# GpSimd stream: result gathers paced by tensor-engine progress, combine split and interleaved with the bf16 splitting of attention parts

A Trainium2 kernel in raw Bass, reviewed for correctness before it was run.

## The reference

~~~python
import numpy as np
import jax
import jax.numpy as jnp
def _softmax(x, axis=-1):
    return jax.nn.softmax(x, axis=axis)
def _gelu(x):
    return jax.nn.gelu(x, approximate=True)
def _silu(x):
    return jax.nn.silu(x)
def _sigmoid(x):
    return jax.nn.sigmoid(x)
def _layernorm(x, axis=-1, eps=1e-05):
    m = jnp.mean(x, axis=axis, keepdims=True)
    v = jnp.var(x, axis=axis, keepdims=True)
    return (x - m) / jnp.sqrt(v + eps)
def _scatter_add(tgt, idx, src, axis=0):
    return tgt.at[idx].add(src)
def _segment_sum(src, seg, n):
    return jax.ops.segment_sum(src, seg, n)
kernel_name = 'mk_macaron_d1_jaxref_r8_b0f5b7'
def setup_inputs(seed: int=0):
    np.random.seed(seed)
    _w = jnp.asarray
    def _L0_attn_setup():
        import jax, jax.numpy as jnp
        import numpy as np
        import math
        B, T, C, H = (2, 256, 128, 16)
        key = jax.random.key(seed)
        ks = jax.random.split(key, 5)
        s = 0.02
        return {'x': jax.random.normal(ks[0], (B, T, C), dtype=jnp.float32), 'W_attn': jax.random.normal(ks[1], (C, 3 * C), dtype=jnp.float32) * s, 'b_attn': jnp.zeros((3 * C,), dtype=jnp.float32), 'W_proj': jax.random.normal(ks[2], (C, C), dtype=jnp.float32) * s, 'b_proj': jnp.zeros((C,), dtype=jnp.float32)}
    _L0_attn_in = _L0_attn_setup()
    def _L0_ffn_setup():
        import jax, jax.numpy as jnp
        import numpy as np
        B, S, H = (1, 128, 128)
        E = 128
        NEXP = 16
        TOPK = 2
        ALPHA = 1.702
        LIMIT = 7.0
        def _moe_forward(x, Wg, bg, Wgu, bgu, Wd, bd):
            b, s, h = x.shape
            xt = x.reshape(-1, h)
            logits = xt @ Wg.T + bg
            top_vals, top_idx = jax.lax.top_k(logits, TOPK)
            rw = jax.nn.softmax(top_vals.astype(jnp.float32), axis=-1).astype(xt.dtype)
            onehot = jax.nn.one_hot(top_idx, NEXP, dtype=xt.dtype)
            cw = jnp.einsum('tk,tke->te', rw, onehot)
            gu = jnp.einsum('th,ehf->tef', xt, Wgu) + bgu[None]
            gate = gu[..., ::2]
            up = gu[..., 1::2]
            gate = jnp.minimum(gate, LIMIT)
            up = jnp.clip(up, -LIMIT, LIMIT)
            glu = gate * jax.nn.sigmoid(gate * ALPHA)
            gated = (up + 1.0) * glu
            out_e = jnp.einsum('tef,efh->teh', gated, Wd) + bd[None]
            out = jnp.einsum('teh,te->th', out_e, cw)
            return out.reshape(b, s, h)
        key = jax.random.key(seed)
        ks = jax.random.split(key, 8)
        hidden_states = jax.random.normal(ks[0], (B, S, H), dtype=jnp.float32)
        Wg = jax.random.normal(ks[1], (NEXP, H), dtype=jnp.float32) / np.sqrt(H)
        bg = jax.random.normal(ks[2], (NEXP,), dtype=jnp.float32) * 0.01
        Wgu = jax.random.normal(ks[3], (NEXP, H, 2 * E), dtype=jnp.float32) / np.sqrt(H)
        bgu = jax.random.normal(ks[4], (NEXP, 2 * E), dtype=jnp.float32) * 0.01
        Wd = jax.random.normal(ks[5], (NEXP, E, H), dtype=jnp.float32) / np.sqrt(E)
        bd = jax.random.normal(ks[6], (NEXP, H), dtype=jnp.float32) * 0.01
        return {'hidden_states': hidden_states, 'Wg': Wg, 'bg': bg, 'Wgu': Wgu, 'bgu': bgu, 'Wd': Wd, 'bd': bd}
    _L0_ffn_in = _L0_ffn_setup()
    _d = {'L0_attn_x': _L0_attn_in['x'], 'L0_attn_W_attn': _L0_attn_in['W_attn'], 'L0_attn_b_attn': _L0_attn_in['b_attn'], 'L0_attn_W_proj': _L0_attn_in['W_proj'], 'L0_attn_b_proj': _L0_attn_in['b_proj'], 'L0_ffn_Wg': _L0_ffn_in['Wg'], 'L0_ffn_bg': _L0_ffn_in['bg'], 'L0_ffn_Wgu': _L0_ffn_in['Wgu'], 'L0_ffn_bgu': _L0_ffn_in['bgu'], 'L0_ffn_Wd': _L0_ffn_in['Wd'], 'L0_ffn_bd': _L0_ffn_in['bd']}
    _x0 = _d['L0_attn_x']
    _d['L0_attn_x'] = jax.random.normal(jax.random.fold_in(jax.random.key(seed), 1), (16, 256, 128), dtype=_x0.dtype)
    del _x0
    return _d
def reference(L0_attn_x, L0_attn_W_attn, L0_attn_b_attn, L0_attn_W_proj, L0_attn_b_proj, L0_ffn_Wg, L0_ffn_bg, L0_ffn_Wgu, L0_ffn_bgu, L0_ffn_Wd, L0_ffn_bd):
    def _L0_attn_ref(x, W_attn, b_attn, W_proj, b_proj):
        import jax, jax.numpy as jnp
        import numpy as np
        import math
        B, T, C, H = (2, 256, 128, 16)
        Bx, Tx, Cx = x.shape
        hd = Cx // H
        qkv = x @ W_attn + b_attn
        q, k, v = jnp.split(qkv, 3, axis=-1)
        q = q.reshape(Bx, Tx, H, hd).transpose(0, 2, 1, 3)
        k = k.reshape(Bx, Tx, H, hd).transpose(0, 2, 1, 3)
        v = v.reshape(Bx, Tx, H, hd).transpose(0, 2, 1, 3)
        scale = 1.0 / math.sqrt(hd)
        att = jnp.einsum('bhqd,bhkd->bhqk', q, k) * scale
        causal = jnp.tril(jnp.ones((Tx, Tx), dtype=bool))
        att = jnp.where(causal[None, None, :, :], att, -jnp.inf)
        att = jax.nn.softmax(att, axis=-1)
        y = jnp.einsum('bhqk,bhkd->bhqd', att, v)
        y = y.transpose(0, 2, 1, 3).reshape(Bx, Tx, Cx)
        return y @ W_proj + b_proj
    def _L0_ffn_ref(hidden_states, Wg, bg, Wgu, bgu, Wd, bd):
        import jax, jax.numpy as jnp
        import numpy as np
        B, S, H = (1, 128, 128)
        E = 128
        NEXP = 16
        TOPK = 2
        ALPHA = 1.702
        LIMIT = 7.0
        def _moe_forward(x, Wg, bg, Wgu, bgu, Wd, bd):
            b, s, h = x.shape
            xt = x.reshape(-1, h)
            logits = xt @ Wg.T + bg
            top_vals, top_idx = jax.lax.top_k(logits, TOPK)
            rw = jax.nn.softmax(top_vals.astype(jnp.float32), axis=-1).astype(xt.dtype)
            onehot = jax.nn.one_hot(top_idx, NEXP, dtype=xt.dtype)
            cw = jnp.einsum('tk,tke->te', rw, onehot)
            gu = jnp.einsum('th,ehf->tef', xt, Wgu) + bgu[None]
            gate = gu[..., ::2]
            up = gu[..., 1::2]
            gate = jnp.minimum(gate, LIMIT)
            up = jnp.clip(up, -LIMIT, LIMIT)
            glu = gate * jax.nn.sigmoid(gate * ALPHA)
            gated = (up + 1.0) * glu
            out_e = jnp.einsum('tef,efh->teh', gated, Wd) + bd[None]
            out = jnp.einsum('teh,te->th', out_e, cw)
            return out.reshape(b, s, h)
        return _moe_forward(hidden_states, Wg, bg, Wgu, bgu, Wd, bd)
    x = L0_attn_x
    x = x + 0.5 * _L0_ffn_ref(_layernorm(x, axis=-1), L0_ffn_Wg, L0_ffn_bg, L0_ffn_Wgu, L0_ffn_bgu, L0_ffn_Wd, L0_ffn_bd)
    x = x + _L0_attn_ref(_layernorm(x, axis=-1), L0_attn_W_attn, L0_attn_b_attn, L0_attn_W_proj, L0_attn_b_proj)
    x = x + 0.5 * _L0_ffn_ref(_layernorm(x, axis=-1), L0_ffn_Wg, L0_ffn_bg, L0_ffn_Wgu, L0_ffn_bgu, L0_ffn_Wd, L0_ffn_bd)
    return x
_drawn_inputs = setup_inputs
def setup_inputs(seed=0):
    import zlib
    import numpy as np
    out = dict(_drawn_inputs(seed))
    spreads = {'L0_attn_b_attn': (0.0, 0.1), 'L0_attn_b_proj': (0.0, 0.1)}
    factors = {'L0_attn_W_attn': 3.327, 'L0_ffn_bgu': 3.824, 'L0_ffn_bd': 4.164}
    for name, (base, spread) in spreads.items():
        noise = np.random.default_rng([zlib.crc32(name.encode()), seed]).standard_normal(out[name].shape)
        drawn = base * np.exp(spread * noise) if base else spread * noise
        out[name] = jnp.asarray(drawn.astype(out[name].dtype))
    for name, factor in factors.items():
        out[name] = (out[name] * factor).astype(out[name].dtype)
    return out
~~~

## The kernel before

This version passed the check below.

Parts that the change does not touch are left out, as marked.

~~~python
from contextlib import ExitStack
import numpy as np
import concourse.bass as bass
from concourse import mybir
F32 = mybir.dt.float32
F32R = mybir.dt.float32r
BF16 = mybir.dt.bfloat16
I32 = mybir.dt.int32
U32 = mybir.dt.uint32
ALU = mybir.AluOpType
ACT = mybir.ActivationFunctionType
AX = mybir.AxisListType
P = 128
B, T, C = 16, 256, 128
N = B * T
NT = N // P
QUAD = 4
NQ = NT // QUAD
GROUPS = ((0, 1), (1, 2), (2, 4), (4, 8))
MERGED = NQ - 2
E, TOPK, F = 16, 2, 128
SIDES = 2
QSIDE = NQ // SIDES
TSIDE = NT // SIDES
REGION = N // SIDES + P
TILES = TSIDE * TOPK + E
TABW = 2 * TILES
LAST = C - 1
UNROLL = 8
DUOS = UNROLL // 2
TURNS = TILES // UNROLL
PAIRS = TILES // 2
ALPHA, LIMIT, EPS = 1.702, 7.0, 1e-5
ROUND = 1.5 * 2.0 ** 23
EW = 2 * F + C
WB = EW + C
NEG = -1e30
NEG_BELOW = 1e8
H, D = 16, 8
SCALE = D ** -0.5
GRP = 4
QT = T // P
HALF = P // 2
PARTS = HALF // D
QUARTER = P // 4
MAXP = 2
SLOTS = 4
UNITS = SLOTS * GRP
TURNS_A = B // SLOTS
K_ID, K_TRI = 0, 128
K_E, K_BASE, K_ROW, K_ROW128 = 256, 272, 304, 305
K_U = 306
K_Z, K_MQ, K_MK = 338, 466, 594
K_SEL = 722
K_EW = K_SEL + GRP * P
K_W = K_EW + E
# ... lines 57 to 93 left out
def build_block(nc, x, w_g, g_last, w_gu, up_last, w_d, b_d, attn_last, b_proj, w_attn, w_proj, konst, out):
    ctx = ExitStack()
    with ctx:
        def sb(name, shape, dt=F32):
            return ctx.enter_context(nc.sbuf_tensor(name, shape, dt))
        def sem(name):
            return ctx.enter_context(nc.semaphore(name))
        banks = ctx.enter_context(nc.psum_tensor("banks", [P, 8, 512], F32))
        bank = [banks[:, i, :] for i in range(8)]
        rows_dram = nc.dram_tensor("rows_by_expert", (P + SIDES * E * REGION, C), F32, kind="Internal").ap()
        stack_dram = [[nc.dram_tensor(f"{n}_by_part{i}", (P, PARTS, QUAD * P), BF16, kind="Internal").ap() for i in range(2)] for n in "qk"]
        results_dram = [nc.dram_tensor(f"results_by_tile{g}", (TILES * P, C), F32, kind="Internal").ap() for g in range(SIDES)]
        xs = sb("x_resident", [P, QT + NT, C])
        xr = xs[:, QT:, :]
        kc = sb("konst_sb", [P, K_W])
        ident = kc[:, K_ID:K_ID + P]
# ... lines 110 to 121 left out
        VW = 6 * 2 * D
# ... lines 123 to 144 left out
        tilepos = sb("tilepos", [P, NT * TOPK], I32)
        wts = sb("wts", [P, TOPK, NT])
        cnt = sb("cnt", [E, P])
        cntr = sb("cntr", [E, P])
# ... lines 149 to 175 left out
        xaT = xnT[:, 1, :]
        parts = [sb(f"{n}_parts", [P, 3, QUAD * P], BF16) for n in "qk"]
        rest = [sb(f"{n}_rest", [P, QUAD * P]) for n in "qk"]
        stack = [sb(f"{n}_stack", [P, SLOTS // 2, H // 2, QUAD * P], BF16) for n in "qk"]
        mraw = sb("mraw", [P, 2, QT, GRP])
# ... lines 181 to 190 left out
        gu_last = by_token[:, 0:E * 2 * F]
        wg_last = rest[0][:, 0:E]
        w_in_last = rest[0][:, E:E + 3 * C]
        a_yg = sb("yg", [P, QUAD * TOPK, C])
        last_row = rest[0].rearrange("p (n c) -> p n c", c=C)
        def merged(f, q):
            return f == 1 and q < MERGED
        def rows_of(f, q):
            at = NT * C + q * QUAD * C if f == 0 else SLOTS * QT * GRP * VW + 3 * GRP * P + q * QUAD * C
# ... lines 200 to 202 left out
        def before(q):
            return q + q // QSIDE
        def xnT_of(f, q):
            return xT.rearrange("p a c -> p (a c)") if merged(f, q) else xnT[:, q % 2, :]
# ... lines 207 to 210 left out
        def router_step(s, unit_of_first):
            q, odd = divmod(s - unit_of_first, 2)
            return q if not odd and 0 <= q < MERGED else None
        def read_until(s):
            return sum(2 * q + first <= s for q in range(MERGED) for first in (3, 5))
        last_results = by_token.rearrange("p (n c) -> p n c", c=C)
        s_const = sem("s_const")
        s_wexp = sem("s_wexp")
# ... lines 219 to 249 left out
        s_w = sem("s_w")
        s_y = sem("s_y")
        s_ysb = [sem(f"s_ysb{k}") for k in range(DUOS)]
        s_store = [sem(f"s_store{k}") for k in range(DUOS)]
        s_got = [sem(f"s_got{i}") for i in range(NQ)]
        s_comb = sem("s_comb")
        s_out = sem("s_out")
        s_watt = sem("s_watt")
        s_asetup = sem("s_asetup")
        s_read = sem("s_read")
        a_comb = sem("a_comb")
        a_half = sem("a_half")
        a_mid = sem("a_mid")
        a_got = sem("a_got")
        a_veps = sem("a_veps")
        a_rstd = sem("a_rstd")
# ... lines 266 to 269 left out
        a_high = [sem(f"a_{n}_high") for n in "qk"]
        a_rest = [sem(f"a_{n}_rest") for n in "qk"]
        a_low = [sem(f"a_{n}_low") for n in "qk"]
        a_spread = [sem(f"a_{n}_spread") for n in "qk"]
        a_v = sem("a_v")
# ... lines 275 to 280 left out
        a_mT = sem("a_mT")
        a_st = sem("a_st")
        a_exp = sem("a_exp")
        a_pv = sem("a_pv")
# ... lines 285 to 298 left out
        def stack_pair(sp, turn, half):
# ... lines 300 to 302 left out
            for which in range(2):
                sp.wait_ge(a_low[which], x + 1)
                if which == 0 and not first:
                    sp.wait_ge(a_st, scored)
                src, dst = parts[which], stack_dram[which][half]
                if which == 0:
                    for a in range(2):
                        sp.dma_start(dst[:, 3 * a:3 * a + 3, :], src[:, a:a + 1, :].to_broadcast([P, 3, QUAD * P])).then_inc(a_spread[0], 16)
                    sp.dma_start(dst[:, 6:8, :], src[:, 2:3, :].to_broadcast([P, 2, QUAD * P])).then_inc(a_spread[0], 16)
                else:
                    for a in range(2):
# ... lines 314 to 324 left out
        def _(sp):
            sp.dma_start(xr[:, 0:QUAD, :], x_t[:, 0:QUAD, :]).then_inc(s_x[0], 16)
            sp.dma_start(kc[:, :], konst).then_inc(s_const, 16)
            sp.dma_start(wg[:, :], w_g).then_inc(s_const, 16)
            sp.dma_start(wg_last[:, :], g_last.partition_broadcast(P)).then_inc(s_const, 16)
            for q in range(1, NQ):
                sp.dma_start(xr[:, QUAD * q:QUAD * q + QUAD, :], x_t[:, QUAD * q:QUAD * q + QUAD, :]).then_inc(s_x[q], 16)
            sp.dma_start(bias_in[:, :], b_proj).then_inc(s_bias3, 16)
            w_of_expert = w_all.rearrange("p (e w) -> p e w", e=E)
# ... lines 334 to 341 left out
            sp.dma_start(rows_dram[0:SIDES * E * REGION, :].rearrange("(r w) c -> w r c", w=REGION)[0:P, :, :],
                         zeros[:, :].unsqueeze(1).to_broadcast([P, SIDES * E, C])).then_inc(s_zero, 16)
            sp.wait_ge(s_setup, 3)
            for r, part in enumerate((bias_hi, bias_mid, bias_lo)):
# ... lines 346 to 350 left out
                    sp.dma_start(tab[0:1, g, k * TILES:(k + 1) * TILES], tabc[0:TILES, k:k + 1]).then_inc(s_tab, 16)
                sp.wait_ge(s_tab, 32 * (p + 1))
            def load(p, t, k, rows):
                beyond_first(sp, s_xTp, p * PAIRS + (t * DUOS + (k + 1 - DUOS)))
                for i in range(2):
                    u = 2 * k + i
                    sp.dma_start(xt[:, u, :], rows_dram[bass.ds(rows[k % 2 * 2 + i], P), :]).then_inc(s_xt[u], 16)
            def load_turn(p, t):
                for k in range(DUOS):
                    if k % 2 == 0:
                        rows = registers(nc, sp, tab[0:1, p % SIDES, bass.ds(t * UNROLL + (TILES + 2 * k), 4)], SIDES * E * REGION)
                    load(p, t, k, rows)
            def experts(p):
                load_turn(p, 1)
                with sp.Fori(2, TURNS) as t:
                    load_turn(p, t)
            for f in range(2):
                first, second = 2 * f, 2 * f + 1
                if f == 1:
                    stack_rest(sp)
                table_of(first)
                if f == 0:
                    sp.wait_ge(s_zero, 16)
                sp.wait_ge(s_scat[0], 16 * TOPK * TSIDE * (f + 1))
                load_turn(first, 0)
                table_of(second)
                experts(first)
                sp.wait_ge(s_scat[1], 16 * TOPK * TSIDE * (f + 1))
                load_turn(second, 0)
                experts(second)
                if f == 0:
                    stack_pair(sp, 0, 0)
            for q in range(NQ):
                sp.wait_ge(s_comb, q + 1)
                sp.dma_start(out_t[:, QUAD * q:QUAD * q + QUAD, :], xr[:, QUAD * q:QUAD * q + QUAD, :]).then_inc(s_out, 16)
            sp.wait_ge(s_out, 16 * NQ)
        @block.gpsimd
        def _(pool):
            nc.gpsimd.memset(zeros[:, :], 0.0).then_inc(s_pool, 1)
            nc.gpsimd.memset(neghalf[:, :], -0.5).then_inc(s_pool, 1)
            pool.wait_ge(s_pool, 2)
            def stored(p):
                for k in range(DUOS):
                    pool.wait_ge(s_store[k], 16 * TURNS * (p + 1))
                pool.wait_ge(s_tilepos, p + 1)
            def gather(q, to, done):
                for j in range(QUAD * TOPK):
                    c = q * QUAD * TOPK + j
                    pool.indirect_dma_start(
                        out=to[:, j, :], out_offset=None,
                        in_=results_dram[q // QSIDE], in_offset=bass.IndirectOffsetOnAxis(ap=tilepos[:, c:c + 1], axis=0)).then_inc(done, 16)
            def gather_pair(x):
                if x % QSIDE == 0:
                    stored(x // QSIDE)
                if x > 0:
                    pool.wait_ge(a_comb, x)
                gather(x, a_yg, a_got)
            def combine(x):
                pool.wait_ge(a_got, (x + 1) * (16 * QUAD * TOPK))
                of_token = a_yg.rearrange("p (n k) c -> p n k c", k=TOPK)
                mine = xr[:, x * QUAD:(x + 1) * QUAD, :]
                nc.gpsimd.tensor_tensor(of_token, of_token, wts[:, :, x * QUAD:(x + 1) * QUAD].rearrange("p k n -> p n k").unsqueeze(3).to_broadcast([P, QUAD, TOPK, C]),
                                        ALU.mult).then_inc(a_half, 1)
                pool.wait_ge(a_half, 2 * x + 1)
                nc.gpsimd.tensor_tensor(mine, mine, of_token[:, :, 0, :], ALU.add).then_inc(a_half, 1)
                pool.wait_ge(a_half, 2 * x + 2)
                nc.gpsimd.tensor_tensor(mine, mine, of_token[:, :, 1, :], ALU.add).then_inc(a_comb, 1)
            def root_of_pair(x):
                pool.wait_ge(a_veps, x + 1)
                nc.gpsimd.tensor_tensor(a_rs[:, :], a_ve[:, :], neghalf[:, 0:QUAD], ALU.pow).then_inc(a_rstd, 1)
            def parts_of_pair(x):
                for which in range(2):
                    pool.wait_ge(a_rest[which], x + 1)
                    nc.gpsimd.tensor_copy(parts[which][:, 1, :], rest[which][:, :]).then_inc(a_mid, 1)
                    pool.wait_ge(a_mid, x * 2 + (which - 1))
                    nc.gpsimd.tensor_tensor(parts[which][:, 2, :], rest[which][:, :], parts[which][:, 1, :],
                                            ALU.subtract).then_inc(a_low[which], 1)
            for f in range(2):
                def root(group, lo, hi):
                    pool.wait_ge(s_veps, f * len(GROUPS) + group + 1)
                    ts = slice(lo * QUAD, hi * QUAD)
                    nc.gpsimd.tensor_tensor(rstd[:, ts], veps[:, ts], neghalf[:, ts], ALU.pow).then_inc(s_rstd, 1)
                def scatter(q):
                    pool.wait_ge(s_pos, f * NQ + q + 1)
                    for i in range(QUAD):
                        for k in range(TOPK):
                            c = (QUAD * q + i) * TOPK + k
                            pool.indirect_dma_start(
                                out=rows_dram, out_offset=bass.IndirectOffsetOnAxis(ap=posi[:, c:c + 1], axis=0),
                                in_=rows_of(f, q)[:, i, :], in_offset=None).then_inc(s_scat[q // QSIDE], 16)
                if f == 0:
                    for group, (lo, hi) in enumerate(GROUPS[:-1]):
                        root(group, lo, hi)
                    scatter(0)
                    root(len(GROUPS) - 1, *GROUPS[-1])
                    for q in range(1, NQ):
                        scatter(q)
                    pool.wait_ge(s_fixed, 4)
                    nc.gpsimd.memset(vz[:, :, :], 0.0).then_inc(s_pool, 1)
                    pool.wait_ge(s_pool, 3)
                    nc.gpsimd.memset(vz_pairs[:, :, 0:3:2, D:2 * D], 1.0).then_inc(s_vz, 1)
                    gather_pair(0)
                    combine(0)
                    root_of_pair(0)
                    gather_pair(1)
                    combine(1)
                    root_of_pair(1)
                    gather_pair(2)
                    combine(2)
                    for x in range(1, B // 2):
                        parts_of_pair(x)
                        if x + 1 < B // 2:
                            root_of_pair(x + 1)
                        if x + 2 < B // 2:
                            gather_pair(x + 2)
                            combine(x + 2)
                else:
                    for group in range(MERGED // 2):
                        root(group, 2 * group, 2 * group + 2)
                    for q in range(MERGED - 1):
                        scatter(q)
                    root(MERGED // 2, MERGED, NQ)
                    for q in range(MERGED - 1, NQ):
                        scatter(q)
                    for q in range(NQ):
                        if q % QSIDE == 0:
                            stored(SIDES + q // QSIDE)
                        gather(q, last_results[:, q * QUAD * TOPK:(q + 1) * QUAD * TOPK, :], s_got[q])
        def attention_scalar(act, router):
            def evac_xT(x, at=7):
                act.wait_ge(a_Tp, x + 1)
                nc.scalar.activation(xaT[:, :], bank[at][:, :], ACT.Identity).then_inc(a_xT, 1)
            def high(which, x, at=7):
                act.wait_ge(a_made[which], x + 1)
                beyond_first(act, a_spread[which], x * 48)
                nc.scalar.activation(parts[which][:, 0, :], bank[at][:, :], ACT.Identity).then_inc(a_high[which], 1)
            def evac_v(x, half, at=7):
                act.wait_ge(a_v, x + 1)
                to = vz_pairs[:, half * 4 * QT * GRP:(half + 1) * 4 * QT * GRP, 0:3:2, 0:D]
                nc.scalar.activation(to, bank[at][:, :].rearrange("p (a j d) -> p a j d", j=2, d=D), ACT.Identity).then_inc(a_vs, 1)
            def evac_max(t, s):
                n = t * UNITS + s
                act.wait_ge(a_mTp, n + 1)
                beyond_first(act, a_st, n - 1)
                nc.scalar.activation(mT[:, s % 2, :], bank[7][:, 0:QT * P], ACT.Identity, scale=-1.0).then_inc(a_mT, 1)
            def exp(t, s):
                n = t * UNITS + s
                act.wait_ge(a_st, n + 1)
                nc.scalar.activation(pT[:, s % 2, :],
                                     banks[:, 3:6, :].rearrange("p a q -> p (a q)"), ACT.Exp, scale=SCALE).then_inc(a_exp, 1)
            def evac_sums(b):
                act.wait_ge(a_pv, (b + 1) * GRP)
                act.wait_ge(a_ytok, b + 1)
                nc.scalar.activation(ysum[:, :], bank[6][:, :], ACT.Identity).then_inc(a_ysum, 1)
            def evac_y_channels(b):
                act.wait_ge(a_ych, b + 2)
                nc.scalar.activation(yT[:, :], bank[7][:, 0:QT * P], ACT.Identity).then_inc(a_yT, 1)
            def first_pair(p, t, k):
                if p != 1:
                    return
                if (t, k) == (TURNS - 2, 3):
                    evac_xT(0, 4)
                if (t, k) == (TURNS - 1, 0):
                    high(0, 0, 4)
                if (t, k) == (TURNS - 1, 1):
                    high(1, 0, 5)
                if (t, k) == (TURNS - 1, 3):
                    act.wait_ge(s_vz, 1)
                    evac_v(0, 0, 4)
                if (t, k) == (TURNS, 3):
                    evac_xT(1, 5)
            def unit(t, s):
                t, s = t + s // UNITS, s % UNITS
# ... lines 524 to 547 left out
        def _(act):
# ... lines 549 to 555 left out
            def router_of_last_turn(t, s):
                if isinstance(t, int) and t == TURNS_A - 1:
                    if router_step(s, 2) is not None:
                        evac_xn(1, router_step(s, 2))
            for f in range(2):
# ... lines 561 to 566 left out
                act.wait_ge(s_mask, (f + 1) * NQ)
                nc.scalar.activation(wts[:, 0, :], gap[:, :], ACT.Sigmoid).then_inc(s_wts, 1)
                nc.scalar.activation(wts[:, 1, :], gap[:, :], ACT.Sigmoid, scale=-1.0).then_inc(s_wts, 1)
                if f == 0:
                    act.wait_ge(s_wexp, 64)
                    act.wait_ge(s_fixed, 4)
                held = {}
                def copy_weights(p, t, k):
                    if isinstance(t, int) and (t, k) == (0, 0):
                        act.wait_ge(s_tab, 32 * (p + 1))
                    key = (p, t if isinstance(t, int) else str(t), k // 2)
                    if key not in held:
                        held[key] = registers(nc, act, tab[0:1, p % SIDES, bass.ds(t * UNROLL + k // 2 * 4, 4)], (E - 1) * WB)
                    beyond_first(act, s_y, p * PAIRS + (t * DUOS + (k + 1 - DUOS)))
                    for i in range(2):
                        last = nc.scalar.activation(w_tile[:, 2 * k + i, :], w_all[:, bass.ds(held[key][k % 2 * 2 + i], EW)], ACT.Identity)
                    last.then_inc(s_w, 1)
                def evac_x(p, t, k):
                    act.wait_ge(s_xTp, p * PAIRS + (t * DUOS + (k + 1)))
                    nc.scalar.activation(xT[:, k % 2, :], bank[k % 2][:, 0:2 * P], ACT.Identity).then_inc(s_xT, 1)
                def sigmoid(p, t, k):
                    act.wait_ge(s_gu, p * PAIRS + (t * DUOS + (k + 1)))
                    nc.scalar.activation(sig[:, k % 2, :, :].rearrange("p n f -> p (n f)"), bank[2 + k % 2][:, 0:2 * P],
                                         ACT.Sigmoid, scale=ALPHA).then_inc(s_sig, 1)
# ... lines 591 to 594 left out
        def attention_vector(dve, ch, router, in_tiles):
            def row(x, i):
                return xr[:, bass.ds(x * QUAD + i, 1), :].rearrange("p a c -> p (a c)")
            def settle():
                ch.wait()
                ch.mark(nc.vector.memset(spare[:, :], 0.0))
            def stats(x):
                dve.wait_ge(a_comb, x + 1)
                ch.mark(nc.vector.memset(spare[:, :], 0.0))
                for i in range(QUAD):
# ... lines 605 to 608 left out
                ch.wait()
                nc.vector.tensor_scalar(a_ve[:, :], a_mv[:, :, 1], EPS, None, ALU.add).then_inc(a_veps, 1)
            def normalise(x):
                dve.wait_ge(a_rstd, x + 1)
                beyond_first(dve, a_Tp, x)
                if isinstance(x, int) and x == 0:
                    nc.vector.memset(xa[:, :, LAST:C], 1.0)
                for i in range(QUAD):
                    last = nc.vector.tensor_scalar(xa[:, i, 0:LAST], row(x, i)[:, 0:LAST], a_mv[:, i, 0:1], a_rs[:, i:i + 1], ALU.subtract, ALU.mult)
                last.then_inc(a_xn, 1)
            def split_rest(which, x, at=7):
                dve.wait_ge(a_high[which], x + 1)
                beyond_first(dve, a_low[which], x)
                nc.vector.tensor_tensor(rest[which][:, :], bank[at][:, :], parts[which][:, 0, :], ALU.subtract).then_inc(a_rest[which], 1)
            def row_max(t, s):
                n = t * UNITS + s
                dve.wait_ge(a_s, n + 1)
                for g in range(GRP):
                    for qt in range(QT):
                        of = bank[0][:, g * P:(g + 1) * P] if qt == 0 else bank[1 + g % 2][:, g // 2 * T:(g // 2 + 1) * T]
                        lag = kc[:, K_MQ:K_MQ + P] if qt == 0 else kc[:, K_Z:K_Z + T]
                        last = nc.vector.tensor_tensor_reduce(masked[:, (3 * g + qt) * P:(3 * g + 2 * qt + 1) * P], of, lag, 1.0, NEG * NEG_BELOW, ALU.add, ALU.max, mraw[:, s % 2, qt, g:g + 1])
                        last.then_inc(a_read, 1)
                dve.wait_ge(a_read, n * 2 * GRP + 2 * GRP)
                beyond_first(dve, a_mTp, n)
                ch.mark(nc.vector.tensor_copy(mparts[:, :, 0, :], mraw[:, s % 2, :, :]))
                ch.wait()
                nc.vector.tensor_tensor(mparts[:, :, 1, :], mraw[:, s % 2, :, :], mparts[:, :, 0, :], ALU.subtract).then_inc(a_max, 1)
            def divide(b):
                dve.wait_ge(a_ytok, b + 2)
                by_head = bank[7][:, :].rearrange("p (a w) -> p a w", w=2 * D)
                ch.mark(nc.vector.reciprocal(rsum[:, :], by_head[:, :, D]))
                ch.wait()
                nc.vector.tensor_tensor(yn.rearrange("p (a d) -> p a d", d=D), by_head[:, :, 0:D], rsum[:, :].unsqueeze(2).to_broadcast([P, QT * H, D]),
                                        ALU.mult).then_inc(a_yn, 1)
            def add_attention(b):
                dve.wait_ge(a_proj, b + 2)
                rows = xs[:, bass.ds((b + 1) * QT, QT), :].rearrange("p n c -> p (n c)")
                nc.vector.tensor_tensor(rows, bank[7][:, 0:QT * C], rows, ALU.add).then_inc(a_x2, 1)
            def parts_of_first(which):
                split_rest(which, 0, 4 + which)
                dve.wait_ge(a_rest[which], 1)
                ch.mark(nc.vector.tensor_copy(parts[which][:, 1, :], rest[which][:, :]))
                ch.wait()
                nc.vector.tensor_tensor(parts[which][:, 2, :], rest[which][:, :], parts[which][:, 1, :],
                                        ALU.subtract).then_inc(a_low[which], 1)
            def first_pair(p, t, k):
                if p == 0 and t == 0:
                    if k == 0:
                        in_tiles(0)
# ... lines 659 to 674 left out
            def unit(t, s):
# ... lines 676 to 684 left out
                if steps.divide is not None:
                    divide(steps.divide)
                if steps.combine is not None:
                    stats(steps.combine)
                if steps.normalise is not None:
                    normalise(steps.normalise)
                if steps.add is not None:
                    add_attention(steps.add)
                router(t, s, False)
            def units():
# ... lines 695 to 701 left out
        def _(dve):
            ch = Chain(dve, s_vec)
            def setup():
                dve.wait_ge(s_const, 48)
                nc.vector.tensor_copy(tri[:, :], kc[:, K_TRI:K_TRI + P]).then_inc(s_setup, 1)
                ch.mark(nc.vector.memset(ones[:, :], 1.0))
                nc.vector.tensor_tensor(wg[0:LAST, :], wg[0:LAST, :], wg_last[0:LAST, :], ALU.subtract).then_inc(s_setup, 1)
                nc.vector.memset(by_token.rearrange("p (n c) -> p n c", c=C)[:, NT:, LAST:C], 1.0)
                ch.mark(nc.vector.tensor_copy(utri[:, :], kc[0:E, K_U:K_U + 2 * E]))
# ... lines 711 to 717 left out
            for f in range(2):
                def stats(q):
# ... lines 720 to 723 left out
                    for t in range(QUAD * q, QUAD * q + QUAD):
                        ch.mark(nc.vector.bn_stats(st6[:, t, :], xr[:, t, :]))
                    ch.wait()
                    for t in range(QUAD * q, QUAD * q + QUAD):
                        ch.mark(nc.vector.bn_aggr(mv[:, t, :], st6[:, t, :]))
                def variances(q0, q1):
                    ch.wait()
                    ts = slice(QUAD * q0, QUAD * q1)
                    nc.vector.tensor_scalar(veps[:, ts], mv[:, ts, 1], EPS, None, ALU.add).then_inc(s_veps, 1)
                def normalise(q):
                    if f == 1 and q == NQ - 1:
                        nc.vector.memset(last_row[:, :, LAST:C], 1.0)
                    dve.wait_ge(s_rstd, q // 2 + len(GROUPS) + 1 if f == 1 else root_of(q) + 1)
                    for t in range(QUAD * q, QUAD * q + QUAD):
                        last = nc.vector.tensor_scalar(rows_of(f, q)[:, t - QUAD * q, 0:LAST], xr[:, t, 0:LAST], mv[:, t, 0:1], rstd[:, t:t + 1],
                                                       ALU.subtract, ALU.mult)
                    last.then_inc(s_xn, 1)
                reads = {}
                def read(q, what, ins):
                    if merged(f, q):
                        ins.then_inc(s_read, 1)
                        reads[what, q] = len(reads) + 1
                    else:
                        ch.mark(ins)
# ... lines 748 to 755 left out
                def top2(q):
# ... lines 757 to 761 left out
                    for i in range(QUAD):
                        ch.mark(nc.vector.max_index(mi[:, QUAD * q + i, :], mx[:, QUAD * q + i, :], lg[:, q, i, :]))
                    ch.mark(nc.vector.tensor_tensor(gap[:, ts], mx[:, ts, 0], mx[:, ts, 1], ALU.subtract))
                    ch.wait()
                    ch.mark(nc.vector.tensor_copy(mif[:, ts, :], mi[:, ts, 0:TOPK]))
                    ch.wait()
                    ch.mark(nc.vector.tensor_tensor(
                        oh[:, ts, :, :].rearrange("p n k e -> p (n k) e"),
                        kc[:, K_E:K_E + E].unsqueeze(1).to_broadcast([P, QUAD * TOPK, E]),
                        mif[:, ts, :].rearrange("p n k -> p (n k)").unsqueeze(2).to_broadcast([P, QUAD * TOPK, E]), ALU.is_equal))
                    ch.wait()
                    ch.mark(nc.vector.tensor_tensor(mask[:, ts, :], oh[:, ts, 0, :], oh[:, ts, 1, :], ALU.add))
                    ch.wait()
                    ch.mark(nc.vector.tensor_reduce(msum[:, q, :], mask[:, ts, :].rearrange("p n e -> p e n"), AX.X, ALU.add))
                    ch.wait()
                    nc.vector.tensor_tensor(macc[:, before(q) + 1, :], macc[:, before(q), :], msum[:, q, :], ALU.add).then_inc(s_mask, 1)
                def read_ranks(q):
                    dve.wait_ge(s_rank, f * NQ + q + 1)
                    read(q, "ranks", nc.vector.tensor_tensor(rank[:, q, :, :], ranks_bank(f, q).rearrange("p (n e) -> p n e", n=QUAD),
                                                             kc[:, K_BASE + q // QSIDE * E:K_BASE + (q // QSIDE + 1) * E].unsqueeze(1).to_broadcast([P, QUAD, E]), ALU.add))
                def positions(q):
                    after_read(q, "ranks")
                    for k in range(TOPK):
                        ch.mark(nc.vector.tensor_tensor(
                            rsel[:, q, :, :].rearrange("p (n k) e -> p n k e", k=TOPK)[:, :, k, :],
                            oh[:, QUAD * q:QUAD * q + QUAD, k, :], rank[:, q, :, :], ALU.mult))
                    ch.wait()
                    cs = slice(QUAD * TOPK * q, QUAD * TOPK * (q + 1))
# ... lines 790 to 825 left out
                def table(p):
# ... lines 827 to 832 left out
                    ch.wait()
                    nc.vector.tensor_scalar(ntile[:, :], cntr[:, :], -ROUND, None, ALU.add).then_inc(s_ntile, 1)
                    dve.wait_ge(s_cum, p + 1)
                    ch.mark(nc.vector.tensor_copy(cum[:, :], bank[7][:, 0:2 * E]))
# ... lines 837 to 851 left out
                def in_tiles(p):
# ... lines 853 to 859 left out
                    ch.wait()
                    nc.vector.tensor_tensor(tilepos[:, cs], ofs[:, :], posf[:, cs], ALU.add).then_inc(s_tilepos, 1)
                def adjust(n):
                    w_of = w_all.rearrange("p (e w) -> p e w", e=E)[0:LAST, 4 * n:4 * n + 4, 0:2 * F]
                    dve.wait_ge(s_wexp, 64)
                    nc.vector.tensor_tensor(w_of, w_of, gu_last[0:LAST, n * 8 * F:(n + 1) * 8 * F].rearrange("p (e w) -> p e w", e=4),
                                            ALU.subtract).then_inc(s_fixed, 1)
                def adjust_attention():
                    dve.wait_ge(s_watt, 48)
                    nc.vector.tensor_tensor(w_in[0:LAST, :], w_in[0:LAST, :], w_in_last[0:LAST, :], ALU.subtract).then_inc(s_asetup, 1)
                if f == 0:
                    first_pair, units = attention_vector(dve, ch, router, in_tiles)
# ... lines 872 to 917 left out
                def gate(p, t, k):
                    dve.wait_ge(s_sig, p * PAIRS + (t * DUOS + (k + 1)))
                    gu = bank[2 + k % 2]
                    gated, ups = (buf[:, k % 2, :, :].rearrange("p n f -> p (n f)") for buf in (sig, upc))
                    ch.mark(nc.vector.scalar_tensor_tensor(out=gated, in0=gu[:, 0:2 * P], scalar=LIMIT, in1=gated, op0=ALU.min, op1=ALU.mult))
                    ch.mark(nc.vector.tensor_scalar(ups, gu[:, 2 * P:4 * P], LIMIT, -LIMIT, ALU.min, ALU.max))
                    ch.wait()
                    nc.vector.scalar_tensor_tensor(out=gT[:, k, :], in0=ups, scalar=1.0, in1=gated, op0=ALU.add, op1=ALU.mult).then_inc(s_gated, 1)
                held = {}
                def evac_y(p, t, k):
# ... lines 928 to 932 left out
                    beyond_first(dve, s_store[k], p * TURNS * 16 + t * 16)
                    dve.wait_ge(s_y, p * PAIRS + (t * DUOS + (k + 1)))
                    for i in range(2):
                        last = nc.vector.tensor_tensor(ysb[:, k, i, :], bank[6 + k % 2][:, i * C:(i + 1) * C],
                                                       w_all[:, bass.ds(held[key][k % 2 * 2 + i] + EW, C)], ALU.add)
                    last.then_inc(s_ysb[k], 1)
                def later(p, t, k):
                    if (p, t) == (2, 0):
                        if k == 0:
# ... lines 942 to 947 left out
                for q in range(NQ):
                    dve.wait_ge(s_got[q], 16 * QUAD * TOPK)
                    for k in range(TOPK):
                        for t in range(q * QUAD, (q + 1) * QUAD):
# ... lines 952 to 958 left out
        def attention_tensor(pe, router):
# ... lines 960 to 1012 left out
            def weights(t, s):
# ... lines 1014 to 1053 left out
                nc.tensor.matmul(bank[5].rearrange("p (g k) -> p g k", g=GRP), identb[:, :],
                                 mask_k[:, :].unsqueeze(1).to_broadcast([P, GRP, P]), start=False, stop=True).then_inc(a_st, 1)
            def weigh_values(t, s):
                n, v, j = t * UNITS + s, s // GRP, s % GRP
# ... lines 1058 to 1093 left out
            def first_pair(p, t, k):
# ... lines 1095 to 1105 left out
                if (t, k) == (TURNS - 1, 2):
                    pe.wait_ge(a_rest[0], 1)
                    values(0, 4)
                if (t, k) == (TURNS, 2):
                    pe.wait_ge(a_rest[1], 1)
                    pe.wait_ge(a_vs, 1)
                    rows_T(1, 5)
# ... lines 1113 to 1182 left out
        def _(pe):
            pe.wait_ge(s_const, 48)
            pe.wait_ge(s_setup, 2)
            for f in range(2):
# ... lines 1187 to 1202 left out
                def ranks(q):
# ... lines 1204 to 1212 left out
                    nc.tensor.matmul(o.rearrange("p (n e) -> p n e", n=QUAD), ones[:, :],
                                     macc[:, before(q), :].unsqueeze(1).to_broadcast([P, QUAD, E]), start=False, stop=True).then_inc(s_rank, 1)
                def router(s):
                    if router_step(s, 2) is not None:
# ... lines 1217 to 1221 left out
                def counts(p):
                    nc.tensor.matmul(bank[6][0:E, 0:P], macc[:, before(QSIDE * (p % SIDES + 1) - 1) + 1, :], ones[:, :], start=True, stop=True)
                    nc.tensor.matmul(bank[6][:, P:P + E], ones[:, :], macc[:, before(QSIDE * (p % SIDES + 1) - 1) + 1, :], start=True, stop=True).then_inc(s_count, 1)
                    pe.wait_ge(s_ntile, p + 1)
                    nc.tensor.matmul(bank[7][:, 0:2 * E], ntile[:, :], utri[:, :], start=True, stop=True).then_inc(s_cum, 1)
# ... lines 1227 to 1247 left out
                def gate_up(p, t, k):
                    pe.wait_ge(s_w, p * PAIRS + (t * DUOS + (k + 1)))
                    pe.wait_ge(s_xT, p * PAIRS + (t * DUOS + (k + 1)))
                    beyond_first(pe, s_gated, p * PAIRS + (t * DUOS + (k - 1)))
                    for i in range(2):
# ... lines 1253 to 1259 left out
                def down(p, t, k):
                    pe.wait_ge(s_gated, p * PAIRS + (t * DUOS + (k + 1)))
                    beyond_first(pe, s_ysb[(k + 2) % DUOS], p * TURNS + (t + k // 2))
                    for i in range(2):
                        for h in range(2):
                            last = nc.tensor.matmul(bank[6 + k % 2][h * HALF:(h + 1) * HALF, i * C:(i + 1) * C],
                                                    gT[:, k, i * P + h * HALF:i * P + (h + 1) * HALF],
                                                    w_tile[:, 2 * k + i, 2 * F:EW], start=i == 0, stop=i == 1)
                    last.then_inc(s_y, 1)
                expert_passes(pe, f, (1, turn_x), (2, gate_up), (4, down), hook=first_pair if f == 0 else None)
class Steps:
# ... lines 1271 to 1346 left out
_OUT = (B, T, C)
def kernel(**inputs):
# ... lines 1349 to 1371 left out
    for name, a in parts.items():
        arrays[f"in_{name}"] = np.ascontiguousarray(a)
        aps[name] = nc.dram_tensor(f"in_{name}", a.shape, mybir.dt.from_np(a.dtype), kind="ExternalInput").ap()
    out = nc.dram_tensor("out", (N, C), F32, kind="ExternalOutput").ap()
# ... lines 1376 to 1379 left out
~~~

## The change

The change spreads the indirect gathers of expert results over time, so that they do not arrive as one burst among the row loads, weight work and attention traffic. Each paced gather waits for a given count of `s_y` (expert pairs finished) or `a_st` (attention units scored). The combine is split into `weigh` and two `add_result` calls, placed in the attention loop before, between and after the two halves of `parts_of`, so GpSimd works while it would otherwise wait for `a_rest`. The gathers for the next pair are likewise split around `root_of_pair`, so that the reciprocal root keeps its place in the stream.

~~~diff
--- before.py
+++ after.py
@@ -392,40 +392,44 @@
             def stored(p):
                 for k in range(DUOS):
                     pool.wait_ge(s_store[k], 16 * TURNS * (p + 1))
                 pool.wait_ge(s_tilepos, p + 1)
-            def gather(q, to, done):
-                for j in range(QUAD * TOPK):
+            def gather(q, to, done, those, paces=None):
+                for j in those:
+                    if paces is not None:
+                        pool.wait_ge(*paces[j])
                     c = q * QUAD * TOPK + j
                     pool.indirect_dma_start(
                         out=to[:, j, :], out_offset=None,
                         in_=results_dram[q // QSIDE], in_offset=bass.IndirectOffsetOnAxis(ap=tilepos[:, c:c + 1], axis=0)).then_inc(done, 16)
-            def gather_pair(x):
-                if x % QSIDE == 0:
+            def gather_pair(x, those, paces):
+                if x % QSIDE == 0 and those[0] == 0:
                     stored(x // QSIDE)
-                if x > 0:
+                if x > 0 and those[0] == 0:
                     pool.wait_ge(a_comb, x)
-                gather(x, a_yg, a_got)
+                gather(x, a_yg, a_got, those, paces)
+            yg_of_token = a_yg.rearrange("p (n k) c -> p n k c", k=TOPK)
+            def weigh(x):
+                pool.wait_ge(a_got, (x + 1) * (16 * QUAD * TOPK))
+                nc.gpsimd.tensor_tensor(yg_of_token, yg_of_token, wts[:, :, x * QUAD:(x + 1) * QUAD].rearrange("p k n -> p n k").unsqueeze(3).to_broadcast([P, QUAD, TOPK, C]),
+                                        ALU.mult).then_inc(a_half, 1)
+            def add_result(x, k):
+                mine = xr[:, x * QUAD:(x + 1) * QUAD, :]
+                pool.wait_ge(a_half, 2 * x + 1 + k)
+                nc.gpsimd.tensor_tensor(mine, mine, yg_of_token[:, :, k, :], ALU.add).then_inc((a_half, a_comb)[k], 1)
             def combine(x):
-                pool.wait_ge(a_got, (x + 1) * (16 * QUAD * TOPK))
-                of_token = a_yg.rearrange("p (n k) c -> p n k c", k=TOPK)
-                mine = xr[:, x * QUAD:(x + 1) * QUAD, :]
-                nc.gpsimd.tensor_tensor(of_token, of_token, wts[:, :, x * QUAD:(x + 1) * QUAD].rearrange("p k n -> p n k").unsqueeze(3).to_broadcast([P, QUAD, TOPK, C]),
-                                        ALU.mult).then_inc(a_half, 1)
-                pool.wait_ge(a_half, 2 * x + 1)
-                nc.gpsimd.tensor_tensor(mine, mine, of_token[:, :, 0, :], ALU.add).then_inc(a_half, 1)
-                pool.wait_ge(a_half, 2 * x + 2)
-                nc.gpsimd.tensor_tensor(mine, mine, of_token[:, :, 1, :], ALU.add).then_inc(a_comb, 1)
+                weigh(x)
+                for k in range(TOPK):
+                    add_result(x, k)
             def root_of_pair(x):
                 pool.wait_ge(a_veps, x + 1)
                 nc.gpsimd.tensor_tensor(a_rs[:, :], a_ve[:, :], neghalf[:, 0:QUAD], ALU.pow).then_inc(a_rstd, 1)
-            def parts_of_pair(x):
-                for which in range(2):
-                    pool.wait_ge(a_rest[which], x + 1)
-                    nc.gpsimd.tensor_copy(parts[which][:, 1, :], rest[which][:, :]).then_inc(a_mid, 1)
-                    pool.wait_ge(a_mid, x * 2 + (which - 1))
-                    nc.gpsimd.tensor_tensor(parts[which][:, 2, :], rest[which][:, :], parts[which][:, 1, :],
-                                            ALU.subtract).then_inc(a_low[which], 1)
+            def parts_of(which, x):
+                pool.wait_ge(a_rest[which], x + 1)
+                nc.gpsimd.tensor_copy(parts[which][:, 1, :], rest[which][:, :]).then_inc(a_mid, 1)
+                pool.wait_ge(a_mid, x * 2 + (which - 1))
+                nc.gpsimd.tensor_tensor(parts[which][:, 2, :], rest[which][:, :], parts[which][:, 1, :],
+                                        ALU.subtract).then_inc(a_low[which], 1)
             for f in range(2):
                 def root(group, lo, hi):
                     pool.wait_ge(s_veps, f * len(GROUPS) + group + 1)
                     ts = slice(lo * QUAD, hi * QUAD)
@@ -448,23 +452,36 @@
                     pool.wait_ge(s_fixed, 4)
                     nc.gpsimd.memset(vz[:, :, :], 0.0).then_inc(s_pool, 1)
                     pool.wait_ge(s_pool, 3)
                     nc.gpsimd.memset(vz_pairs[:, :, 0:3:2, D:2 * D], 1.0).then_inc(s_vz, 1)
-                    gather_pair(0)
+                    every = range(QUAD * TOPK)
+                    of_first = [(s_y, PAIRS + 4 + j) for j in every]
+                    of_second = [(s_y, PAIRS + 14 + j) for j in every]
+                    gather_pair(0, every, of_first)
                     combine(0)
+                    gather_pair(1, every[0:4], of_second)
                     root_of_pair(0)
-                    gather_pair(1)
+                    gather_pair(1, every[4:8], of_second)
                     combine(1)
                     root_of_pair(1)
-                    gather_pair(2)
-                    combine(2)
+                    gather_pair(2, every, [(s_y, 2 * PAIRS)] * len(every))
                     for x in range(1, B // 2):
-                        parts_of_pair(x)
-                        if x + 1 < B // 2:
+                        later, latest = x + 1 < B // 2, x + 2 < B // 2
+                        of_units = [(a_st, 8 * (x - 1) + n) for n in (2, 3, 4, 5, 6, 6, 7, 8)]
+                        if later:
+                            weigh(x + 1)
+                        parts_of(0, x)
+                        if later:
+                            add_result(x + 1, 0)
+                        parts_of(1, x)
+                        if later:
+                            add_result(x + 1, 1)
+                        if latest:
+                            gather_pair(x + 2, every[0:2], of_units)
+                        if later:
                             root_of_pair(x + 1)
-                        if x + 2 < B // 2:
-                            gather_pair(x + 2)
-                            combine(x + 2)
+                        if latest:
+                            gather_pair(x + 2, every[2:8], of_units)
                 else:
                     for group in range(MERGED // 2):
                         root(group, 2 * group, 2 * group + 2)
                     for q in range(MERGED - 1):
@@ -474,9 +491,10 @@
                         scatter(q)
                     for q in range(NQ):
                         if q % QSIDE == 0:
                             stored(SIDES + q // QSIDE)
-                        gather(q, last_results[:, q * QUAD * TOPK:(q + 1) * QUAD * TOPK, :], s_got[q])
+                        paces = [(s_y, 3 * PAIRS + 4 + (q * QUAD * TOPK + j) * 2 // 3) for j in range(QUAD * TOPK)] if q < QSIDE else None
+                        gather(q, last_results[:, q * QUAD * TOPK:(q + 1) * QUAD * TOPK, :], s_got[q], range(QUAD * TOPK), paces)
         def attention_scalar(act, router):
             def evac_xT(x, at=7):
                 act.wait_ge(a_Tp, x + 1)
                 nc.scalar.activation(xaT[:, :], bank[at][:, :], ACT.Identity).then_inc(a_xT, 1)
~~~

## The check

The check is the build for the chip, then a run in the instruction-level simulator with its race detector on. The run must end, and the outputs must be finite and agree with the reference within bounds. The ways it can end:

A. it passes
B. a data race: two accesses to the same memory (SBUF, PSUM or DRAM) that nothing orders, a PSUM bank conflict among them
C. a semaphore race: a wait that different increments can meet, or an increment or clear that is not ordered with a wait and can change what the wait sees
D. deadlock or hang: instructions wait on each other for ever, whether the build finds the cycle, the simulator stops, or the run times out
E. NaN or inf turns up in an output or on the way
F. wrong values: finite, but they differ from the reference by more than the check allows
G. a read of memory that was never written or still holds another tile's data, or an access out of bounds
H. the build refuses the kernel: no space, an operand or instruction that the hardware rules do not allow, or a check of the builder such as low-precision accumulation
I. the chip stops the program with an error

## The review, before the run

**Buffers and counts**

- `a_yg` reuse is safe. The first part of each gather waits `a_comb >= x`, later parts follow in program order, and `weigh` waits `(x + 1) * 128`, the total of all gathers issued.
- `a_half` is safe. `weigh` brings it to 2x+1 and `add_result(x, 0)` to 2x+2. The waits are `2 * x + 1 + k`.
- `a_mid` still rises by one per `parts_of`, from x = 1. The waits 1, 2, 3… match.
- `stored` runs once per side, because `those[0] == 0` holds only for the first part. `paces[j]` uses the absolute j, and every list has eight entries.
- `wts`, `tilepos` and `results_dram` are rewritten for the second FFN only after a chain through `a_comb` and `stats(7)`. Delaying `combine` does not break it.
- `s_y` and `a_st` are raised only by the tensor engine and never cleared, so the new waits are not ambiguous.
- The last-FFN pace peaks at 72 + 4 + 31*2//3 = 96, exactly the 4 * 24 increments available.
- The arithmetic and dtypes are unchanged, so values cannot move.

**New ordering in the attention loop**

`add_result(x + 1, 1)` now follows `parts_of(1, x)`. Vector must therefore reach `split_rest(1, x)` before `stats(x + 1)`. The schedule is in a part left out. The old order, parts before root, and the paces of 2 and 3 before `root_of_pair` both suggest this holds.

The highest pace in iteration x is `a_st >= 8x`. Pair x's parts precede it in the GpSimd stream, so the scores it waits for can be produced.

**First pair, the place of least trust**

The new order is `combine(0)`, `gather_pair(1, every[0:4], of_second)`, `root_of_pair(0)`. `of_second` is `PAIRS + 14 + j`, so the four gathers wait for `s_y` = 38, 39, 40, 41. GpSimd cannot issue `root_of_pair(0)` until `s_y` is 41.

`down` raises `s_y` once per pair, so 41 = 24 + 16 + 1 is `down(1, 4, 0)`. The stages are `(1, turn_x), (2, gate_up), (4, down)`, with hooks that run to `(TURNS, 3)`. A lag of four pairs fits this, with the hook taking the leading index. `down(1, 4, 0)` is then issued in tensor step (5, 0).

The consumers of this root come earlier:

- `normalise(0)` waits `a_rstd >= 1`, which only `root_of_pair(0)` raises.
- `rows_T(0)` on the tensor engine transposes that result.
- `evac_xT(0, 4)` on Scalar waits `a_Tp >= 1` at hook `(TURNS - 2, 3)`, which is (4, 3).

The hook for `rows_T(0)` is in a part left out. The visible tensor hooks run one step ahead of Scalar: `values` at (5, 2) against `evac_v` at (5, 3), and `rows_T(1, 5)` at (6, 2) against `evac_xT(1, 5)` at (6, 3). The two projections must also fit between `rows_T(0)` and `values`. That puts `rows_T(0)` at (4, 2), or (4, 3) at the latest.

By then `down` has reached pair 14 or 15, so `s_y` is 39 or 40, below 41. The cycle is:

1. GpSimd waits for `s_y` 41.
2. The tensor engine stands at `rows_T(0)`, ahead of that `down`.
3. Vector stands at `normalise(0)`, waiting for the root.
4. Scalar stands at `evac_xT(0, 4)`.

The old code had `root_of_pair(0)` directly after `combine(0)`, with no such wait. The Trainium skill's "Trainium Architecture — The Big Picture" states that each engine has its own instruction stream and synchronises only through semaphores, so nothing can let the root pass the blocked gathers.

It would be safe only if `rows_T(0)` came after the `down` of step (5, 0), with `normalise(0)` after `gate(1, 4, 0)`.

**Neighbouring paces**

- `of_first` ends at 35, which is tensor step (3, 2). Pair 0's visible hooks start around turn 4, so it looks reachable.
- The second half of gather 1 ends at 45, step (6, 0). That precedes `rows_T(1, 5)` at (6, 2), provided `stats(1)` is not early.
- Gather 2 waits for 48, the end of the pass. Nothing in that pass needs it.

**Chances:** A 27%, B 4%, C 2%, D 62%, E 1%, F 2%, G 1%, H 1%, I 0%.

Forecast: D

## The result

The version deadlocked.

~~~text
DeadlockException: Deadlock detected!
simulate(): machine quiescent with 24 timeline(s) still parked — deadlock:
  core 0 I-13192: parked on SemWait { wait: SyncWait { sync_type: semaphore, id: 141, ant_name: Some("s_xTp"), wait_mode: sem_ge_reg, wait_value: None, wait_reg: Some("SP_tmp_501") }, receive_overhead_ns: 0 }
  core 0 I-1331: parked on SemWait { wait: SyncWait { sync_type: semaphore, id: 149, ant_name: Some("s_y"), wait_mode: sem_ge_imm, wait_value: Some(41), wait_reg: None }, receive_overhead_ns: 8 }
  core 0 I-2864: parked on SemWait { wait: SyncWait { sync_type: semaphore, id: 178, ant_name: Some("a_Tp"), wait_mode: sem_ge_imm, wait_value: Some(1), wait_reg: None }, receive_overhead_ns: 8 }
  core 0 I-2866: parked on DeviceAcquire { device: Engine { engine: Activation, component: WAIT_STAGE }, role: OTHER, parts: DeviceParts { mask: 65535, mode: 0 } }
  core 0 I-2868: parked on DeviceAcquire { device: Engine { engine: Activation, component: WAIT_STAGE }, role: OTHER, parts: DeviceParts { mask: 65535, mode: 0 } }
  core 0 I-2873: parked on DeviceAcquire { device: Engine { engine: Activation, component: WAIT_STAGE }, role: OTHER, parts: DeviceParts { mask: 65535, mode: 0 } }
  core 0 I-5334: parked on SemWait { wait: SyncWait { sync_type: semaphore, id: 176, ant_name: Some("a_rstd"), wait_mode: sem_ge_imm, wait_value: Some(1), wait_reg: None }, receive_overhead_ns: 7 }
  core 0 I-5335: parked on DeviceAcquire { device: Engine { engine: DVE, component: WAIT_STAGE }, role: OTHER, parts: DeviceParts { mask: 65535, mode: 0 } }
  core 0 I-5336: parked on DeviceAcquire { device: Engine { engine: DVE, component: WAIT_STAGE }, role: OTHER, parts: DeviceParts { mask: 65535, mode: 0 } }
  core 0 I-5337: parked on DeviceAcquire { device: Engine { engine: DVE, component: WAIT_STAGE }, role: OTHER, parts: DeviceParts { mask: 65535, mode: 0 } }
  core 0 I-5338: parked on DeviceAcquire { device: Engine { engine: DVE, component: WAIT_STAGE }, role: OTHER, parts: DeviceParts { mask: 65535, mode: 0 } }
  core 0 I-5340: parked on DeviceAcquire { device: Engine { engine: DVE, component: WAIT_STAGE }, role: OTHER, parts: DeviceParts { mask: 65535, mode: 0 } }
  core 0 I-5341: parked on DeviceAcquire { device: Engine { engine: DVE, component: WAIT_STAGE }, role: OTHER, parts: DeviceParts { mask: 65535, mode: 0 } }
  core 0 I-5343: parked on DeviceAcquire { device: Engine { engine: DVE, component: WAIT_STAGE }, role: OTHER, parts: DeviceParts { mask: 65535, mode: 0 } }
[cut]
~~~

## The repair

A later version passed the same check. Against the failing version:

~~~diff
--- before.py
+++ after.py
@@ -448,20 +448,20 @@
                     scatter(0)
                     root(len(GROUPS) - 1, *GROUPS[-1])
                     for q in range(1, NQ):
                         scatter(q)
                     pool.wait_ge(s_fixed, 4)
                     nc.gpsimd.memset(vz[:, :, :], 0.0).then_inc(s_pool, 1)
                     pool.wait_ge(s_pool, 3)
                     nc.gpsimd.memset(vz_pairs[:, :, 0:3:2, D:2 * D], 1.0).then_inc(s_vz, 1)
                     every = range(QUAD * TOPK)
-                    of_first = [(s_y, PAIRS + 4 + j) for j in every]
-                    of_second = [(s_y, PAIRS + 14 + j) for j in every]
+                    of_first = [(s_y, PAIRS + 2 + j) for j in every]
+                    of_second = [(s_y, PAIRS + 10 + j + j // 4 * 2) for j in every]
                     gather_pair(0, every, of_first)
                     combine(0)
                     gather_pair(1, every[0:4], of_second)
                     root_of_pair(0)
                     gather_pair(1, every[4:8], of_second)
                     combine(1)
                     root_of_pair(1)
                     gather_pair(2, every, [(s_y, 2 * PAIRS)] * len(every))
                     for x in range(1, B // 2):
~~~

## Why

**The fault.** Two lines together put a wait ahead of the work that must release it:

- `of_second = [(s_y, PAIRS + 14 + j) for j in every]`
- `gather_pair(1, every[0:4], of_second)`, which stands before `root_of_pair(0)`

`TILES` is 16 * 2 + 16 = 48, so `PAIRS` is 24. The four gathers wait for `s_y` at 38, 39, 40 and 41. `gather` runs `pool.wait_ge(*paces[j])` before each DMA, in GpSimd's own order. The root of pair 0 therefore cannot be issued until `s_y` is 41. The old code had no such wait between `combine(0)` and `root_of_pair(0)`.

`evac_y` waits for `p * PAIRS + (t * DUOS + (k + 1))`, so 41 = 24 + 16 + 1 belongs to `down(1, 4, 0)`.

**The message.** One instruction is parked on `s_y` with `wait_value: Some(41)`. On GpSimd only `of_second[3]` has that value: `of_first` ends at 35 and the last FFN starts at 76. The wait for 40 stood just before it and was passed, so `s_y` stopped at exactly 40.

**The ring, in code order.**

1. GpSimd: the wait for 41 comes before `root_of_pair(0)`, the first increment of `a_rstd`.
2. Vector: parked on `a_rstd` at 1, the wait that opens `normalise(0)`. The `gate` and `evac_y` work coded after it cannot run.
3. Scalar: parked on `a_Tp` at 1, which is `evac_xT(0, 4)` at hook (4, 3). The weight copies and evacuations behind it stand still.
4. The tensor engine would have to finish `down(1, 4, 0)`, which likely stands behind `rows_T(0)`, the transposes of what `normalise(0)` makes. It did not.

SP's wait on `s_xTp` is most simply a consequence, since its row loads follow the tensor engine's progress.

**The repair.** The new `of_second` is `PAIRS + 10 + j + j // 4 * 2`. Its first half is 34 to 37, and its second half is 40 to 43. The waits ahead of `root_of_pair(0)` now end at 37. The failing run reached 40 without that root, so 37 can be met without it too. This is a cure: the ring is broken, and the later version passed.

Of that line, only the first four values remove this deadlock. By the same count any value up to 40 ahead of the root would have broken this ring (not run).

The new `of_first` (26 to 33) is not needed for it. The failing run had already passed 35 and `combine(0)`, since both precede the parked wait. It lets the gathers of pair 0 start earlier.

**Not settled.**

- The list is cut, so no tensor-engine place is shown. It may stand at the transposes of pair 0, or at another wait on the stalled Vector or Scalar. The line that places `rows_T(0)` and Vector's hook for `normalise(0)` are left out.
- The second half of `of_second` now ends at 43 instead of 45. Whether 45 would have closed a second ring before `root_of_pair(1)` was not run separately.

## On a chip

It would hang a chip too. The waits are real semaphore waits in the instruction streams, and the Trainium skill's "Debugging Trainium Hangs" lists an unsatisfiable set of semaphore waits as a cause of kernel hangs. No chip run is shown.

## The review in hindsight

The forecast was right, and the deciding step was to put numbers on the paces that stand ahead of `root_of_pair(0)`: 38 to 41, with 41 read as `down(1, 4, 0)`. It then compared them with how far the tensor engine could get, "39 or 40, below 41". The run stopped at 40. The places it named for GpSimd, Vector and Scalar are the ones in the message.

One inference was looser than its wording. It put `rows_T(0)` at "(4, 2), or (4, 3) at the latest" and made it the tensor engine's stopping point. The message as printed shows no tensor-engine place. With its own lag of four pairs, a stop at (4, 2) leaves `s_y` at 39 at most, so a count of 40 rules that step out as the stopping point. The conclusion holds.

## What to carry to other kernels

A wait added only to pace work still blocks everything behind it in that engine's stream. For each one, find what stands behind it in that stream and who consumes it. Then count how far the paced-on semaphore can rise while those consumers are stalled, and keep the pace at or below that count. This checks one ring; other waits need their own check. Here 41 against a reachable 40 stopped the kernel, and the later version, with 37 there, passed.
